# A full post-LN block (latent attention, mixing layer, top-2 expert FFN) written with hand-placed semaphores on five engine streams

A Trainium2 kernel in raw Bass, reviewed for correctness before it was run.

## The reference

~~~python
import numpy as np
import jax
import jax.numpy as jnp
def _softmax(x, axis=-1):
    return jax.nn.softmax(x, axis=axis)
def _gelu(x):
    return jax.nn.gelu(x, approximate=True)
def _silu(x):
    return jax.nn.silu(x)
def _sigmoid(x):
    return jax.nn.sigmoid(x)
def _layernorm(x, axis=-1, eps=1e-05):
    m = jnp.mean(x, axis=axis, keepdims=True)
    v = jnp.var(x, axis=axis, keepdims=True)
    return (x - m) / jnp.sqrt(v + eps)
def _scatter_add(tgt, idx, src, axis=0):
    return tgt.at[idx].add(src)
def _segment_sum(src, seg, n):
    return jax.ops.segment_sum(src, seg, n)
kernel_name = 'mk_seq_postln_d1_jaxref_r8_aeb6fc'
def setup_inputs(seed: int=0):
    np.random.seed(seed)
    _w = jnp.asarray
    def _L0_attn_setup():
        import jax, jax.numpy as jnp
        import numpy as np
        D_MODEL, N_HEADS, N_KV, HEAD_DIM, D_LAT = (128, 8, 2, 128, 32)
        N_REP = N_HEADS // N_KV
        B, T = (2, 256)
        key = jax.random.key(seed)
        ks = jax.random.split(key, 8)
        s = lambda fan_in: 1.0 / np.sqrt(fan_in)
        return {'x': jax.random.normal(ks[0], (B, T, D_MODEL), jnp.float32), 'wq': jax.random.normal(ks[1], (D_MODEL, N_HEADS * HEAD_DIM), jnp.float32) * s(D_MODEL), 'wk_down': jax.random.normal(ks[2], (D_MODEL, N_KV * D_LAT), jnp.float32) * s(D_MODEL), 'wv_down': jax.random.normal(ks[3], (D_MODEL, N_KV * D_LAT), jnp.float32) * s(D_MODEL), 'wk_up': jax.random.normal(ks[4], (D_LAT, HEAD_DIM), jnp.float32) * s(D_LAT), 'wv_up': jax.random.normal(ks[5], (D_LAT, HEAD_DIM), jnp.float32) * s(D_LAT), 'wo': jax.random.normal(ks[6], (N_HEADS * HEAD_DIM, D_MODEL), jnp.float32) * s(N_HEADS * HEAD_DIM)}
    _L0_attn_in = _L0_attn_setup()
    def _L0_ffn_setup():
        import jax, jax.numpy as jnp
        import numpy as np
        TOP_K = 2
        EPS = 1e-05
        def layer_norm(x, g, b):
            mu = jnp.mean(x, axis=-1, keepdims=True)
            var = jnp.mean(jnp.square(x - mu), axis=-1, keepdims=True)
            return (x - mu) * jax.lax.rsqrt(var + EPS) * g + b
        key = jax.random.key(seed)
        ks = jax.random.split(key, 12)
        B, S, D, F, E = (2, 256, 128, 512, 8)
        std = 0.02
        return {'x': jax.random.normal(ks[0], (B, S, D), jnp.float32), 'g1': jnp.ones((D,), jnp.float32), 'be1': jnp.zeros((D,), jnp.float32), 'mix_w': jax.random.normal(ks[1], (D, D), jnp.float32) * std, 'mix_b': jnp.zeros((D,), jnp.float32), 'g2': jnp.ones((D,), jnp.float32), 'be2': jnp.zeros((D,), jnp.float32), 'router_w': jax.random.normal(ks[2], (D, E), jnp.float32) * std, 'w1': jax.random.normal(ks[3], (E, D, F), jnp.float32) * std, 'b1': jnp.zeros((E, F), jnp.float32), 'w2': jax.random.normal(ks[4], (E, F, D), jnp.float32) * std, 'b2': jnp.zeros((E, D), jnp.float32)}
    _L0_ffn_in = _L0_ffn_setup()
    _d = {'L0_attn_x': _L0_attn_in['x'], 'L0_attn_wq': _L0_attn_in['wq'], 'L0_attn_wk_down': _L0_attn_in['wk_down'], 'L0_attn_wv_down': _L0_attn_in['wv_down'], 'L0_attn_wk_up': _L0_attn_in['wk_up'], 'L0_attn_wv_up': _L0_attn_in['wv_up'], 'L0_attn_wo': _L0_attn_in['wo'], 'L0_ffn_g1': _L0_ffn_in['g1'], 'L0_ffn_be1': _L0_ffn_in['be1'], 'L0_ffn_mix_w': _L0_ffn_in['mix_w'], 'L0_ffn_mix_b': _L0_ffn_in['mix_b'], 'L0_ffn_g2': _L0_ffn_in['g2'], 'L0_ffn_be2': _L0_ffn_in['be2'], 'L0_ffn_router_w': _L0_ffn_in['router_w'], 'L0_ffn_w1': _L0_ffn_in['w1'], 'L0_ffn_b1': _L0_ffn_in['b1'], 'L0_ffn_w2': _L0_ffn_in['w2'], 'L0_ffn_b2': _L0_ffn_in['b2']}
    _x0 = _d['L0_attn_x']
    _d['L0_attn_x'] = jax.random.normal(jax.random.fold_in(jax.random.key(seed), 1), (32, 256, 128), dtype=_x0.dtype)
    del _x0
    return _d
def reference(L0_attn_x, L0_attn_wq, L0_attn_wk_down, L0_attn_wv_down, L0_attn_wk_up, L0_attn_wv_up, L0_attn_wo, L0_ffn_g1, L0_ffn_be1, L0_ffn_mix_w, L0_ffn_mix_b, L0_ffn_g2, L0_ffn_be2, L0_ffn_router_w, L0_ffn_w1, L0_ffn_b1, L0_ffn_w2, L0_ffn_b2):
    def _L0_attn_ref(x, wq, wk_down, wv_down, wk_up, wv_up, wo):
        import jax, jax.numpy as jnp
        import numpy as np
        D_MODEL, N_HEADS, N_KV, HEAD_DIM, D_LAT = (128, 8, 2, 128, 32)
        N_REP = N_HEADS // N_KV
        B, T = (2, 256)
        Bq, Tq, _ = x.shape
        scale = HEAD_DIM ** (-0.5)
        q = (x @ wq).reshape(Bq, Tq, N_KV, N_REP, HEAD_DIM)
        k_lat = (x @ wk_down).reshape(Bq, Tq, N_KV, D_LAT)
        v_lat = (x @ wv_down).reshape(Bq, Tq, N_KV, D_LAT)
        k = jnp.einsum('bkhl,ld->bkhd', k_lat, wk_up)
        v = jnp.einsum('bkhl,ld->bkhd', v_lat, wv_up)
        scores = jnp.einsum('bqhrd,bkhd->bhrqk', q, k) * scale
        causal = jnp.tril(jnp.ones((Tq, Tq), dtype=bool))
        scores = jnp.where(causal, scores, jnp.finfo(scores.dtype).min)
        probs = jax.nn.softmax(scores, axis=-1)
        y = jnp.einsum('bhrqk,bkhd->bqhrd', probs, v)
        y = y.reshape(Bq, Tq, N_HEADS * HEAD_DIM)
        return y @ wo
    def _L0_ffn_ref(x, g1, be1, mix_w, mix_b, g2, be2, router_w, w1, b1, w2, b2):
        import jax, jax.numpy as jnp
        import numpy as np
        TOP_K = 2
        EPS = 1e-05
        def layer_norm(x, g, b):
            mu = jnp.mean(x, axis=-1, keepdims=True)
            var = jnp.mean(jnp.square(x - mu), axis=-1, keepdims=True)
            return (x - mu) * jax.lax.rsqrt(var + EPS) * g + b
        res = x
        n = layer_norm(x, g1, be1)
        x = res + n + (n @ mix_w + mix_b)
        res = x
        n = layer_norm(x, g2, be2)
        B, S, D = n.shape
        E = w1.shape[0]
        flat = n.reshape(-1, D)
        probs = jax.nn.softmax(flat @ router_w, axis=-1)
        topw, topi = jax.lax.top_k(probs, TOP_K)
        combine = jnp.sum(jax.nn.one_hot(topi, E, dtype=flat.dtype) * topw[..., None], axis=1)
        h = jax.nn.silu(jnp.einsum('td,edf->tef', flat, w1) + b1)
        y = jnp.einsum('tef,efd->ted', h, w2) + b2
        out = jnp.einsum('te,ted->td', combine, y)
        return res + out.reshape(B, S, D)
    x = L0_attn_x
    x = _layernorm(x + _L0_attn_ref(x, L0_attn_wq, L0_attn_wk_down, L0_attn_wv_down, L0_attn_wk_up, L0_attn_wv_up, L0_attn_wo), axis=-1)
    x = _layernorm(x + _L0_ffn_ref(x, L0_ffn_g1, L0_ffn_be1, L0_ffn_mix_w, L0_ffn_mix_b, L0_ffn_g2, L0_ffn_be2, L0_ffn_router_w, L0_ffn_w1, L0_ffn_b1, L0_ffn_w2, L0_ffn_b2), axis=-1)
    return x
_drawn_inputs = setup_inputs
def setup_inputs(seed=0):
    import zlib
    import numpy as np
    out = dict(_drawn_inputs(seed))
    spreads = {'L0_ffn_g1': (1.0, 0.2),
     'L0_ffn_be1': (0.0, 0.1),
     'L0_ffn_mix_b': (0.0, 0.1),
     'L0_ffn_g2': (1.0, 0.6),
     'L0_ffn_be2': (0.0, 0.8),
     'L0_ffn_b1': (0.0, 0.8),
     'L0_ffn_b2': (0.0, 0.8)}
    factors = {'L0_ffn_router_w': 7.694, 'L0_ffn_w1': 8.0, 'L0_ffn_w2': 8.0}
    for name, (base, spread) in spreads.items():
        noise = np.random.default_rng([zlib.crc32(name.encode()), seed]).standard_normal(out[name].shape)
        drawn = base * np.exp(spread * noise) if base else spread * noise
        out[name] = jnp.asarray(drawn.astype(out[name].dtype))
    for name, factor in factors.items():
        out[name] = (out[name] * factor).astype(out[name].dtype)
    return out
~~~

## The kernel

A first version; none has passed the check yet.

The kernel computes the whole layer in two phases over 32 batches. Phase one pipelines projection, causal attention, three of the four layer norms and the router logits across the engines, and phase two runs all eight experts weighted by a top-2 combine table. The latent up-projections, norm gains and biases are folded into weights during setup, and projections and scores use split hi/lo F32R operands to keep near-fp32 accuracy at F32R speed. Each engine walks the batches through `pairs_of`, peeling the edges and looping over pairs with counts computed from the batch number.

~~~python
from contextlib import ExitStack
import concourse.bass as bass
from concourse import mybir
F32 = mybir.dt.float32
F32R = mybir.dt.float32r
BF16 = mybir.dt.bfloat16
ALU = mybir.AluOpType
ACT = mybir.ActivationFunctionType
AX = mybir.AxisListType
P = 128
EPS = 1e-5
MASKED = -1e30
HEADS = 8
GROUPS = 2
REP = HEADS // GROUPS
LAT = 32
EXPERTS = 8
ACT_HEADS = (0, 2, 3, 5, 6)
class Batch:
    def __init__(self, pair, off, count):
        self.pair, self.off, self.count = pair, off, count
        self.parity = off % 2
    def shift(self, d):
        return Batch(self.pair, self.off + d, self.count)
    def exists(self):
        return not isinstance(self.pair, int) or 0 <= 2 * self.pair + self.off < self.count
    def n(self, per, k=0):
        if per == 0:
            return k
        return self.pair * (2 * per) + (self.off * per + k)
    def uses(self, per=16):
        return self.pair * per + (self.off // 2 + 1) * per
def wait(eng, sem, value):
    if not isinstance(value, int) or value > 0:
        eng.wait_ge(sem, value)
def wait_apart(eng, sem, value, apart):
    if not isinstance(value, int) or value > 0:
        eng.wait_ge(sem, value)
        eng.sem_inc(apart)
def pairs_of(eng, batches, step, before=1, after=2):
    for i in range(-before, 2):
        step(Batch(0, i, batches))
    with eng.Fori(1, batches // 2 - 1) as j:
        step(Batch(j, 0, batches))
        step(Batch(j, 1, batches))
    for i in range(batches - 2, batches + after):
        step(Batch(0, i, batches))
def build(nc, x, wq, wk_down, wv_down, wk_up, wv_up, wo, g1, be1, mix_w, mix_b, g2, be2, router_w, w1, b1, w2, b2, out):
    NB, T, D = x.shape
    F = w1.shape[2]
    FT = F // P
    QT = T // P
    assert D == P and QT == 2 and NB % 2 == 0 and FT == 4
    TILES = NB * QT
    SCALE = float(P) ** -0.5
    HB = HEADS
    x_t = x.rearrange("b (t p) d -> b p t d", p=P)
    out_t = out.rearrange("b (t p) d -> b p t d", p=P)
    x2_d = nc.dram_tensor("x2_scratch", [NB, P, QT, D], F32).ap()
    z2t_d = nc.dram_tensor("z2t_scratch", [NB, P, T], F32).ap()
    with ExitStack() as ctx:
        def sb(name, shape, dt=F32):
            return ctx.enter_context(nc.sbuf_tensor(name, shape, dt))
        def sem(name):
            return ctx.enter_context(nc.semaphore(name))
        bank = [ctx.enter_context(nc.psum_tensor(f"bank{i}", [P, 512], F32)) for i in range(8)]
        SC, PT, YL, PA, PC = bank[0:2], bank[2:4], bank[4:6], bank[6], bank[7]
        ident = sb("ident", [P, P])
        ident_bf = sb("ident_bf", [P, P], BF16)
        mask_bf = sb("mask_bf", [P, P], BF16)
        half_neg = sb("half_neg", [P, QT])
        iota_down = sb("iota_down", [P, EXPERTS])
        wq_sb = sb("wq_sb", [P, HEADS, P])
        wo_sb = sb("wo_sb", [P, HEADS, P])
        wkv_sb = sb("wkv_sb", [P, 2, GROUPS, LAT])
        up_sb = sb("up_sb", [LAT, 2, P])
        vec_sb = sb("vec_sb", [36, P])
        upT = sb("upT", [P, 2, LAT])
        wqT = sb("wqT", [P, HEADS, P])
        absq = sb("absq", [P, HEADS, LAT])
        wq_hi = sb("wq_hi", [P, HEADS, 3, LAT], F32R)
        wq_lo = sb("wq_lo", [P, HEADS, 3, LAT], F32R)
        wkv_hi = sb("wkv_hi", [P, GROUPS, 4, LAT], F32R)
        wkv_lo = sb("wkv_lo", [P, GROUPS, 4, LAT], F32R)
        wvo = sb("wvo", [P, GROUPS, P])
        vecT = sb("vecT", [P, 36])
        mix_sb = sb("mix_sb", [P, P])
        mixb_bc = sb("mixb_bc", [P, P])
        m1 = sb("m1", [P, P])
        c1 = sb("c1", [P, P])
        rw_sb = sb("rw_sb", [P, EXPERTS])
        rg = sb("rg", [P, EXPERTS])
        rb = sb("rb", [P, EXPERTS])
        bcol = sb("bcol", [P, 2, P])
        w1_sb = sb("w1_sb", [P, EXPERTS, F])
        w2_sb = sb("w2_sb", [P, EXPERTS, FT, D])
        b2_bc = sb("b2_bc", [P, EXPERTS, D])
        b1T = sb("b1T", [P, EXPERTS * FT])
        xq = sb("xq", [P, 2, QT, D])
        xr = sb("xr", [P, 2, QT, D])
        xT_hi = sb("xT_hi", [P, T], F32R)
        xT_lo = sb("xT_lo", [P, T], F32R)
        qs = sb("qs", [P, 2, HEADS, T], F32R)
        ks = sb("ks", [P, 2, GROUPS, T], F32R)
        vT = sb("vT", [P, GROUPS, T])
        v_sb = sb("v_sb", [P, 2, QT, GROUPS, LAT])
        negm = sb("negm", [P, 2, QT, HEADS])
        sums = sb("sums", [P, 2, QT, HEADS])
        recips = sb("recips", [P, 2, QT, HEADS])
        recb = sb("recb", [P, QT, HEADS, LAT])
        probs = sb("probs", [P, 4, 3 * P])
        probsT = sb("probsT", [P, 4, 3 * P])
        rs_sb = sb("rs_sb", [P, GROUPS, T])
        ylT = sb("ylT", [P, GROUPS, T])
        a_sb = sb("a_sb", [P, QT, D])
        st1 = sb("st1", [P, QT, 6])
        mv1 = sb("mv1", [P, QT, 2])
        ve1 = sb("ve1", [P, QT])
        r1 = sb("r1", [P, QT])
        u1 = sb("u1", [P, 3, QT])
        rr1 = sb("rr1", [P, QT])
        x1 = sb("x1", [P, QT, D])
        x1c = sb("x1c", [P, QT, D])
        x1T = sb("x1T", [P, T])
        x2 = sb("x2", [P, 2, QT, D])
        x12 = sb("x12", [P, 2, QT, D])
        st2 = sb("st2", [P, QT, 6])
        mv2 = sb("mv2", [P, QT, 2])
        ve2 = sb("ve2", [P, QT])
        r2 = sb("r2", [P, QT])
        z2 = sb("z2", [P, QT, D])
        z2T = sb("z2T", [P, 2, T])
        logits = sb("logits", [P, TILES, EXPERTS])
        rt = [sb(f"rt{i}", [P, TILES, EXPERTS]) for i in range(4)]
        rs1 = [sb(f"rs1_{i}", [P, TILES]) for i in range(4)]
        comb = sb("comb", [P, TILES, EXPERTS])
        zin = sb("zin", [P, 2, T])
        xin = sb("xin", [P, 2, QT, D])
        hT = sb("hT", [P, 2, FT, T])
        acc = sb("acc", [P, QT, D])
        st3 = sb("st3", [P, QT, 6])
        mv3 = sb("mv3", [P, QT, 2])
        ve3 = sb("ve3", [P, QT])
        r3 = sb("r3", [P, QT])
        o_sb = sb("o_sb", [P, 2, QT, D])
        names = ("w_in0 w_in1 w_in2 w_in3 w_in4 const_ready set_pe set_act set_dve xq_in0 xq_in1 xr_in0 xr_in1 "
                 "s1_pe s1_act s1_dve sc_done max_done exp_done pt_done pt_act pt_dve pv_done "
                 "s3_pe s3_act s3_dve s3_pool x2_out0 x2_out1 z_out0 z_out1 route_dve route_act "
                 "apart_pool apart_pe apart_dve zin0 zin1 xin0 xin1 h_done silu_done y_done acc_done fin_dve fin_pool o_out0 o_out1").split()
        S = {n: sem(n) for n in names}
        xq_in = [S["xq_in0"], S["xq_in1"]]
        xr_in = [S["xr_in0"], S["xr_in1"]]
        x2_out = [S["x2_out0"], S["x2_out1"]]
        z_out = [S["z_out0"], S["z_out1"]]
        zin_s = [S["zin0"], S["zin1"]]
        xin_s = [S["xin0"], S["xin1"]]
        o_out = [S["o_out0"], S["o_out1"]]
        w_in = [S[f"w_in{i}"] for i in range(5)]
        const_ready, set_pe, set_act, set_dve = (S[n] for n in "const_ready set_pe set_act set_dve".split())
        s1_pe, s1_act, s1_dve = S["s1_pe"], S["s1_act"], S["s1_dve"]
        sc_done, max_done, exp_done, pt_done, pv_done = (S[n] for n in "sc_done max_done exp_done pt_done pv_done".split())
        pt_act, pt_dve = S["pt_act"], S["pt_dve"]
        s3_pe, s3_act, s3_dve, s3_pool = (S[n] for n in "s3_pe s3_act s3_dve s3_pool".split())
        route_dve, route_act = S["route_dve"], S["route_act"]
        h_done, silu_done, y_done, acc_done = (S[n] for n in "h_done silu_done y_done acc_done".split())
        fin_dve, fin_pool = S["fin_dve"], S["fin_pool"]
        NA = len(ACT_HEADS)
        ND = HEADS - NA
        S1 = 7
        PE3, ACT3, DVE3, POOL3 = 6, 3, 14, 15
        SET_DVE = 15
        def copied(eng, b, h):
            if h in ACT_HEADS:
                wait(eng, pt_act, b.n(NA, sum(k <= h for k in ACT_HEADS)))
            else:
                wait(eng, pt_dve, b.n(ND, sum(k <= h and k not in ACT_HEADS for k in range(HEADS))))
        def lag(b, h, d):
            return (b, h - d) if h >= d else (b.shift(-1), h - d + HEADS)
        block = ctx.enter_context(nc.Block())
        @block.sync
        def _(sp):
            sp.dma_start(wq_sb[:], wq.rearrange("d (h k) -> d h k", h=HEADS)).then_inc(w_in[0], 16)
            sp.dma_start(up_sb[:, 0, :], wk_up).then_inc(w_in[0], 16)
            sp.dma_start(up_sb[:, 1, :], wv_up).then_inc(w_in[0], 16)
            sp.dma_start(wkv_sb[:, 0], wk_down.rearrange("d (g l) -> d g l", g=GROUPS)).then_inc(w_in[0], 16)
            sp.dma_start(wkv_sb[:, 1], wv_down.rearrange("d (g l) -> d g l", g=GROUPS)).then_inc(w_in[0], 16)
            sp.dma_start(wo_sb[:], wo.rearrange("(h k) d -> k h d", h=HEADS)).then_inc(w_in[1], 16)
            sp.dma_start(vec_sb[0:32, :], b1.rearrange("e (f p) -> (e f) p", p=P)).then_inc(w_in[2], 16)
            for n, v in enumerate((g1, be1, g2, be2)):
                sp.dma_start(vec_sb[32 + n:33 + n, :], v.rearrange("(a d) -> a d", a=1)).then_inc(w_in[2], 16)
            sp.dma_start(mix_sb[:], mix_w).then_inc(w_in[2], 16)
            sp.dma_start(mixb_bc[:], mix_b.partition_broadcast(P)).then_inc(w_in[2], 16)
            sp.dma_start(rw_sb[:], router_w).then_inc(w_in[2], 16)
            sp.dma_start(w1_sb[:], w1.rearrange("e d f -> d e f")).then_inc(w_in[3], 16)
            sp.dma_start(w2_sb[:], w2.rearrange("e (f p) d -> p e f d", p=P)).then_inc(w_in[4], 16)
            sp.dma_start(b2_bc[:], b2.partition_broadcast(P)).then_inc(w_in[4], 16)
            def step(i):
                c, p = i.shift(1), i.shift(1).parity
                if c.exists():
                    wait(sp, s1_pe, c.n(S1, 1 - 2 * S1))
                    sp.dma_start(xq[:, p], x_t[dyn(c)]).then_inc(xq_in[p], 16)
                c, p = i, i.parity
                if c.exists():
                    wait(sp, s3_dve, c.n(DVE3, 3 - 2 * DVE3))
                    sp.dma_start(xr[:, p], x_t[dyn(c)]).then_inc(xr_in[p], 16)
                c, p = i.shift(-2), i.parity
                if c.exists():
                    wait(sp, s3_pool, c.n(POOL3, 15))
                    sp.dma_start(x2_d[dyn(c)], x12[:, p]).then_inc(x2_out[p], 16)
                    wait(sp, s3_act, c.n(ACT3, 3))
                    sp.dma_start(z2t_d[dyn(c)], z2T[:, p]).then_inc(z_out[p], 16)
            def dyn(c):
                return c.n(1)
            pairs_of(sp, NB, step)
            for p in range(2):
                sp.wait_ge(x2_out[p], 16 * NB // 2)
                sp.wait_ge(z_out[p], 16 * NB // 2)
            def step(i):
                c, p = i.shift(1), i.shift(1).parity
                if c.exists():
                    wait(sp, y_done, c.n(EXPERTS, -EXPERTS))
                    sp.dma_start(zin[:, p], z2t_d[dyn(c)]).then_inc(zin_s[p], 16)
                    wait(sp, fin_dve, c.n(6, -6))
                    sp.dma_start(xin[:, p], x2_d[dyn(c)]).then_inc(xin_s[p], 16)
                c, p = i.shift(-1), i.shift(-1).parity
                if c.exists():
                    wait(sp, fin_dve, c.n(6, 6))
                    sp.dma_start(out_t[dyn(c)], o_sb[:, p]).then_inc(o_out[p], 16)
            pairs_of(sp, NB, step, after=1)
            for p in range(2):
                sp.wait_ge(o_out[p], 16 * NB // 2)
        @block.gpsimd
        def _(pool):
            pool.memset(ident[:], 0.0).then_inc(const_ready, 1)
            pool.memset(mask_bf[:], 0.0).then_inc(const_ready, 1)
            pool.memset(half_neg[:], -0.5).then_inc(const_ready, 1)
            pool.iota(iota_down[:], pattern=[[-1, EXPERTS]], base=EXPERTS, channel_multiplier=0,
                      allow_small_or_imprecise_dtypes=True).then_inc(const_ready, 1)
            pool.wait_ge(const_ready, 4)
            pool.affine_select(out=ident[:], in_=ident[:], compare_op=ALU.not_equal, fill=1.0,
                               base=0, pattern=[[-1, P]], channel_multiplier=1).then_inc(const_ready, 1)
            pool.affine_select(out=mask_bf[:], in_=mask_bf[:], compare_op=ALU.is_ge, fill=MASKED,
                               base=0, pattern=[[-1, P]], channel_multiplier=1).then_inc(const_ready, 1)
            pool.wait_ge(const_ready, 6)
            pool.tensor_copy(ident_bf[:], ident[:]).then_inc(const_ready, 1)
            def wait(eng, sem, value):
                wait_apart(eng, sem, value, S["apart_pool"])
            def step(i):
                c = i.shift(-1)
                if c.exists():
                    def then(ins, k):
                        ins.then_inc(s3_pool, 1)
                    wait(pool, s3_dve, c.n(DVE3, 1))
                    wait(pool, s3_pe, c.n(PE3, 1 - PE3))
                    then(pool.tensor_copy(recb[:], recips[:, c.parity].unsqueeze(3).broadcast_to([P, QT, HEADS, LAT])), 0)
                    wait(pool, s3_dve, c.n(DVE3, 7))
                    then(pool.tensor_scalar(ve1[:], mv1[:, :, 1], EPS, None, ALU.add, ALU.bypass), 1)
                    wait(pool, s3_pool, c.n(POOL3, 2))
                    then(pool.tensor_tensor(r1[:], ve1[:], half_neg[:], ALU.pow), 2)
                    wait(pool, s3_pool, c.n(POOL3, 3))
                    for t in range(QT):
                        then(pool.tensor_scalar(x1[:, t], a_sb[:, t], mv1[:, t, 0:1], r1[:, t:t + 1],
                                                ALU.subtract, ALU.mult), 3 + t)
                    wait(pool, s3_pool, c.n(POOL3, 5))
                    then(pool.tensor_tensor(x1c[:], x1[:], c1[:].unsqueeze(1).broadcast_to([P, QT, D]), ALU.add), 5)
                    then(pool.tensor_tensor(u1[:, 0], mv1[:, :, 1], r1[:], ALU.mult), 6)
                    wait(pool, s3_pool, c.n(POOL3, 7))
                    then(pool.tensor_tensor(u1[:, 1], u1[:, 0], r1[:], ALU.mult), 7)
                    wait(pool, s3_pool, c.n(POOL3, 8))
                    then(pool.tensor_scalar(u1[:, 2], u1[:, 1], EPS, None, ALU.add, ALU.bypass), 8)
                    wait(pool, s3_pool, c.n(POOL3, 9))
                    then(pool.tensor_tensor(rr1[:], u1[:, 2], half_neg[:], ALU.pow), 9)
                    wait(pool, s3_dve, c.n(DVE3, 13))
                    then(pool.tensor_scalar(ve2[:], mv2[:, :, 1], EPS, None, ALU.add, ALU.bypass), 10)
                    wait(pool, s3_pool, c.n(POOL3, 11))
                    then(pool.tensor_tensor(r2[:], ve2[:], half_neg[:], ALU.pow), 11)
                    wait(pool, s3_pool, c.n(POOL3, 12))
                    for t in range(QT):
                        then(pool.tensor_scalar(z2[:, t], x2[:, c.parity, t], mv2[:, t, 0:1], r2[:, t:t + 1],
                                                ALU.subtract, ALU.mult), 12 + t)
                    wait(pool, x2_out[c.parity], c.uses() - 16)
                    then(pool.tensor_tensor(x12[:, c.parity], x1[:], x2[:, c.parity], ALU.add), 15)
            pairs_of(pool, NB, step)
            def step(i):
                if i.exists():
                    wait(pool, fin_dve, i.n(6, 4))
                    pool.tensor_scalar(ve3[:], mv3[:, :, 1], EPS, None, ALU.add, ALU.bypass).then_inc(fin_pool, 1)
                    wait(pool, fin_pool, i.n(2, 1))
                    pool.tensor_tensor(r3[:], ve3[:], half_neg[:], ALU.pow).then_inc(fin_pool, 1)
            pairs_of(pool, NB, step, before=0, after=0)
        @block.tensor
        def _(pe):
            mm = nc.tensor.matmul
            tr = nc.tensor.transpose
            pe.wait_ge(w_in[0], 80)
            pe.wait_ge(const_ready, 7)
            for n in range(2):
                ins = tr(bank[0][:, n * LAT:(n + 1) * LAT], up_sb[:, n, :], ident[0:LAT, 0:LAT])
            ins.then_inc(set_pe, 1)
            for h in range(HEADS):
                ins = tr(bank[1 + h // 4][:, (h % 4) * P:(h % 4 + 1) * P], wq_sb[:, h, :], ident[:])
            ins.then_inc(set_pe, 1)
            pe.wait_ge(w_in[2], 16 * 8)
            tr(bank[3][:, 0:36], vec_sb[:], ident[0:36, 0:36]).then_inc(set_pe, 1)
            pe.wait_ge(set_act, 2)
            for h in range(HEADS):
                ins = mm(bank[4][:, h * LAT:(h + 1) * LAT], wqT[:, h, :], upT[:, 0, :], start=True, stop=True)
            ins.then_inc(set_pe, 1)
            pe.wait_ge(w_in[1], 16)
            for h in range(HEADS):
                g, r = divmod(h, REP)
                ins = mm(bank[5][LAT * r:LAT * (r + 1), g * P:(g + 1) * P], upT[:, 1, :], wo_sb[:, h, :],
                         start=True, stop=True)
            ins.then_inc(set_pe, 1)
            pe.wait_ge(set_dve, 8)
            mm(bank[6][:, 0:P], bcol[:, 0, :], mix_sb[:], start=True, stop=True)
            mm(bank[6][:, P:P + EXPERTS], bcol[:, 1, :], rw_sb[:], start=True, stop=True).then_inc(set_pe, 1)
            pe.wait_ge(w_in[3], 16)
            for e in range(EXPERTS):
                for f in range(FT):
                    ins = mm(bank[7][:, e * FT + f:e * FT + f + 1], w1_sb[:, e, f * P:(f + 1) * P], vecT[:, 35:36],
                             start=True, stop=True)
            ins.then_inc(set_pe, 1)
            pe.wait_ge(set_act, 3)
            pe.wait_ge(set_dve, SET_DVE)
            def scores(b, h):
                g, p, bk = h // REP, b.parity, SC[h % 2]
                if h == 0:
                    wait(pe, s1_dve, b.n(S1, 2))
                if h % 2 == 0:
                    wait(pe, s1_act, b.n(S1, 4 + h // 2))
                    wait(pe, s1_dve, b.n(S1, 3 + h // 2))
                wait(pe, exp_done, b.n(HB, h - 1))
                for t in range(QT):
                    mm(bk[:, t * T:(t + 1) * T], qs[0:96, p, h, t * P:(t + 1) * P], ks[0:96, p, g, :],
                       start=True, stop=False, skip_group_check=True)
                    ins = mm(bk[:, t * T + t * P:t * T + (t + 1) * P], ident_bf[:], mask_bf[:],
                             start=False, stop=True, skip_group_check=True)
                ins.then_inc(sc_done, 1)
            def transpose_probs(b, h):
                wait(pe, exp_done, b.n(HB, h + 1))
                bb, hh = lag(b, h, 2)
                copied(pe, bb, hh)
                for n in range(3):
                    ins = tr(PT[h % 2][:, n * P:(n + 1) * P], probs[:, h % 4, (0, 1, 2)[n] * P:((0, 1, 2)[n] + 1) * P],
                             ident[:])
                ins.then_inc(pt_done, 1)
            def values(b, h):
                g, r = divmod(h, REP)
                p = b.parity
                copied(pe, b, h)
                if h == 0:
                    wait(pe, s1_dve, b.n(S1, 7))
                    wait(pe, s3_dve, b.n(DVE3, 2 - 2 * DVE3))
                o = YL[p][LAT * r:LAT * (r + 1), :]
                pt = probsT[:, h % 4, :]
                mm(o[:, g * T:(g + 1) * T], v_sb[:, p, 0, g, :], pt[:, 0:T], start=True, stop=False,
                   skip_group_check=True)
                mm(o[:, g * T + P:(g + 1) * T], v_sb[:, p, 1, g, :], pt[:, T:T + P], start=False, stop=True,
                   skip_group_check=True).then_inc(pv_done, 1)
            def s1(c, h):
                if not c.exists() or h > 6:
                    return
                p = c.parity
                if h == 0:
                    wait(pe, s1_dve, c.n(S1))
                    wait(pe, xq_in[p], c.uses())
                    for t in range(QT):
                        ins = tr(PA[:, t * P:(t + 1) * P], xq[:, p, t], ident[:])
                elif h == 6:
                    wait(pe, s1_act, c.n(S1, 7))
                    wait_apart(pe, s1_dve, c.n(S1, 6), S["apart_pe"])
                    for t in range(QT):
                        for g in range(GROUPS):
                            k = (t * GROUPS + g) * LAT
                            ins = tr(PA[:, k:k + LAT], vT[96:128, g, t * P:(t + 1) * P], ident[96:128, 96:128])
                else:
                    hi, lo = (wkv_hi, wkv_lo) if h == 1 else (wq_hi, wq_lo)
                    rows = 4 * LAT if h == 1 else 3 * LAT
                    wait(pe, s1_act, c.n(S1, 1 if h == 1 else h + 1))
                    wait(pe, s1_dve, c.n(S1, h))
                    for n in range(2):
                        j = n if h == 1 else 2 * (h - 2) + n
                        o = PA[0:rows, n * T:(n + 1) * T]
                        w_hi, w_lo = (w[:, j].rearrange("p r l -> p (r l)") for w in (hi, lo))
                        mm(o, w_hi, xT_hi[:], start=True, stop=False)
                        mm(o, w_hi, xT_lo[:], start=False, stop=False)
                        ins = mm(o, w_lo, xT_hi[:], start=False, stop=True)
                ins.then_inc(s1_pe, 1)
            def s3(b, h):
                c = b.shift(-2) if h <= 2 else b.shift(-1)
                if not c.exists():
                    return
                p = c.parity
                if h == 3:
                    wait(pe, s3_pool, c.n(POOL3, 1))
                    wait(pe, s3_dve, c.n(DVE3))
                    for g in range(GROUPS):
                        for t in range(QT):
                            ins = tr(PC[:, (g * QT + t) * P:(g * QT + t + 1) * P],
                                     recb[:, t, g * REP:(g + 1) * REP].rearrange("p h l -> p (h l)"),
                                     ident[:])
                elif h == 4:
                    wait(pe, s3_dve, c.n(DVE3, 2))
                    for t in range(QT):
                        for g in range(GROUPS):
                            ins = mm(PC[:, t * P:(t + 1) * P], ylT[:, g, t * P:(t + 1) * P], wvo[:, g, :],
                                     start=g == 0, stop=g == GROUPS - 1)
                elif h == 6:
                    wait(pe, s3_pool, c.n(POOL3, 5))
                    for t in range(QT):
                        ins = tr(PC[:, t * P:(t + 1) * P], x1[:, t], ident[:])
                elif h == 7:
                    wait(pe, s3_act, c.n(ACT3, 2))
                    for t in range(QT):
                        ins = mm(PC[:, t * P:(t + 1) * P], x1T[:, t * P:(t + 1) * P], m1[:], start=True, stop=True)
                elif h == 1:
                    wait(pe, s3_pool, c.n(POOL3, 14))
                    for t in range(QT):
                        ins = tr(PC[:, t * P:(t + 1) * P], z2[:, t], ident[:])
                elif h == 2:
                    wait(pe, s3_act, c.n(ACT3, 3))
                    for t in range(QT):
                        ins = mm(PC[:, t * EXPERTS:(t + 1) * EXPERTS], z2T[:, p, t * P:(t + 1) * P], rg[:],
                                 start=True, stop=True)
                else:
                    return
                ins.then_inc(s3_pe, 1)
            def step(b):
                for h in range(HEADS):
                    if b.exists():
                        scores(b, h)
                    bb, hh = lag(b, h, 2)
                    if bb.exists():
                        transpose_probs(bb, hh)
                    bb, hh = lag(b, h, 3)
                    if bb.exists():
                        values(bb, hh)
                    s1(b.shift(1), h)
                    s3(b, h)
            pairs_of(pe, NB, step)
            pe.wait_ge(route_dve, 1)
            pe.wait_ge(w_in[4], 32)
            pe.wait_ge(s3_dve, DVE3 * NB)
            def up(b, e):
                p = b.parity
                if e == 0:
                    wait(pe, zin_s[p], b.uses())
                for f in range(FT):
                    if f % 2 == 0:
                        wait(pe, silu_done, b.n(EXPERTS * FT, FT * (e - 2) + f + 2))
                    o = bank[2 * (e % 2) + f // 2]
                    ins = mm(o[:, (f % 2) * T:(f % 2 + 1) * T], w1_sb[:, e, f * P:(f + 1) * P], zin[:, p],
                             start=True, stop=True)
                    if f % 2:
                        ins.then_inc(h_done, 1)
            def down(b, e):
                wait(pe, acc_done, b.n(4 * EXPERTS, 4 * (e - 1)))
                wait(pe, silu_done, b.n(EXPERTS * FT, FT * (e + 1)))
                for t in range(QT):
                    for f in range(FT):
                        ins = mm(bank[4 + e % 2][:, t * P:(t + 1) * P], hT[:, e % 2, f, t * P:(t + 1) * P],
                                 w2_sb[:, e, f, :], start=f == 0, stop=f == FT - 1)
                ins.then_inc(y_done, 1)
            def step(b):
                for e in range(EXPERTS):
                    if b.exists():
                        up(b, e)
                    bb, ee = lag(b, e, 1)
                    if bb.exists():
                        down(bb, ee)
                    if not b.exists():
                        return
            pairs_of(pe, NB, step, before=0, after=1)
        @block.scalar
        def _(act):
            cp = nc.scalar.copy
            act.wait_ge(set_pe, 1)
            cp(upT[:].rearrange("p n l -> p (n l)"), bank[0][:, 0:2 * LAT]).then_inc(set_act, 1)
            act.wait_ge(set_pe, 2)
            cp(wqT[:, 0:4].rearrange("p h k -> p (h k)"), bank[1][:])
            cp(wqT[:, 4:8].rearrange("p h k -> p (h k)"), bank[2][:]).then_inc(set_act, 1)
            act.wait_ge(set_pe, 5)
            cp(wvo[:].rearrange("p g k -> p (g k)"), bank[5][:, 0:2 * P]).then_inc(set_act, 1)
            act.wait_ge(set_dve, SET_DVE)
            def exps(b, h):
                p, bk = b.parity, SC[h % 2]
                wait(act, max_done, b.n(HB, h + 1))
                wait(act, pt_done, b.n(HB, h - 3))
                for t in range(QT):
                    ins = nc.scalar.activation(probs[:, h % 4, t * P:(t + 1 + t) * P], bk[:, t * T:t * T + (t + 1) * P],
                                               ACT.Exp, bias=negm[:, p, t, h:h + 1], accum_out=sums[:, p, t, h:h + 1])
                ins.then_inc(exp_done, 1)
            def copy_probs(b, h):
                if h in ACT_HEADS:
                    wait(act, pt_done, b.n(HB, h + 1))
                    wait(act, pv_done, b.n(HB, h - 3))
                    cp(probsT[:, h % 4, :], PT[h % 2][:, 0:3 * P]).then_inc(pt_act, 1)
            def s1(c, h):
                if not c.exists() or h > 5:
                    return
                p = c.parity
                wait(act, s1_pe, c.n(S1, h + 1))
                if h == 0:
                    cp(xT_hi[:], PA[:, 0:T]).then_inc(s1_act, 1)
                elif h == 1:
                    cp(ks[0:96, p].rearrange("p g t -> p (g t)"), PA[0:96, :]).then_inc(s1_act, 1)
                    cp(vT[96:128].rearrange("p g t -> p (g t)"), PA[96:128, :]).then_inc(s1_act, 1)
                else:
                    j = 2 * (h - 2)
                    cp(qs[0:96, p, j:j + 2].rearrange("p h t -> p (h t)"), PA[0:96, :]).then_inc(s1_act, 1)
            def s3(b, h):
                c = b.shift(-2) if h <= 2 else b.shift(-1)
                if not c.exists():
                    return
                if h == 3:
                    wait(act, s3_pe, c.n(PE3, 1))
                    cp(rs_sb[:].rearrange("p g t -> p (g t)"), PC[:, :]).then_inc(s3_act, 1)
                elif h == 6:
                    wait(act, s3_pe, c.n(PE3, 3))
                    cp(x1T[:], PC[:, 0:T]).then_inc(s3_act, 1)
                elif h == 1:
                    wait(act, s3_pe, c.n(PE3, 5))
                    wait(act, z_out[c.parity], c.uses() - 16 if not isinstance(c.pair, int) else c.uses() - 16)
                    cp(z2T[:, c.parity], PC[:, 0:T]).then_inc(s3_act, 1)
            def step(b):
                for h in range(HEADS):
                    if b.exists():
                        exps(b, h)
                    s1(b.shift(1), h)
                    bb, hh = lag(b, h, 2)
                    if bb.exists():
                        copy_probs(bb, hh)
                    s3(b, h)
            pairs_of(act, NB, step)
            act.wait_ge(route_dve, 2)
            nc.scalar.activation(rt[1][:], rt[0][:], ACT.Exp).then_inc(route_act, 1)
            def step(b):
                for e in range(EXPERTS):
                    for f in range(FT):
                        if f % 2 == 0:
                            wait(act, h_done, b.n(EXPERTS * FT // 2, (e * FT + f) // 2 + 1))
                        if f == 0:
                            wait(act, y_done, b.n(EXPERTS, e - 1))
                        k = e * FT + f
                        nc.scalar.activation(hT[:, e % 2, f, :], bank[2 * (e % 2) + f // 2][:, (f % 2) * T:(f % 2 + 1) * T],
                                             ACT.Silu, bias=b1T[:, k:k + 1]).then_inc(silu_done, 1)
            pairs_of(act, NB, step, before=0, after=0)
        @block.vector
        def _(dve):
            v = nc.vector
            links = [0]
            def link(ins):
                links[0] += 1
                ins.then_inc(set_dve, 1)
                dve.wait_ge(set_dve, links[0])
            dve.wait_ge(set_pe, 3)
            link(v.tensor_copy(vecT[:], bank[3][:, 0:36]))
            link(v.tensor_tensor(mix_sb[:], mix_sb[:], ident[:], ALU.add))
            link(v.tensor_scalar(m1[:], mix_sb[:], vecT[:, 32:33], None, ALU.mult))
            link(v.tensor_scalar(rg[:], rw_sb[:], vecT[:, 34:35], None, ALU.mult))
            link(v.memset(bcol[:], 1.0))
            link(v.tensor_scalar(bcol[:, 0, :], bcol[:, 0, :], vecT[:, 33:34], None, ALU.mult))
            link(v.tensor_scalar(bcol[:, 1, :], bcol[:, 1, :], vecT[:, 35:36], None, ALU.mult))
            link(v.tensor_copy(wkv_hi[:, :, 0:3, :], wkv_sb[:, 0].unsqueeze(2).broadcast_to([P, GROUPS, 3, LAT])))
            v.tensor_copy(wkv_hi[:, :, 3, :], wkv_sb[:, 1])
            link(v.tensor_tensor(wkv_lo[:, :, 0:3, :], wkv_sb[:, 0].unsqueeze(2).broadcast_to([P, GROUPS, 3, LAT]),
                                 wkv_hi[:, :, 0:3, :], ALU.subtract))
            link(v.tensor_tensor(wkv_lo[:, :, 3, :], wkv_sb[:, 1], wkv_hi[:, :, 3, :], ALU.subtract))
            dve.wait_ge(set_pe, 4)
            link(v.tensor_scalar(absq[:].rearrange("p h l -> p (h l)"), bank[4][:, 0:HEADS * LAT], SCALE, None, ALU.mult))
            link(v.tensor_copy(wq_hi[:], absq[:].unsqueeze(2).broadcast_to([P, HEADS, 3, LAT])))
            link(v.tensor_tensor(wq_lo[:], absq[:].unsqueeze(2).broadcast_to([P, HEADS, 3, LAT]), wq_hi[:], ALU.subtract))
            dve.wait_ge(set_pe, 6)
            v.tensor_tensor(c1[:], bank[6][:, 0:P], mixb_bc[:], ALU.add)
            link(v.tensor_copy(rb[:], bank[6][:, P:P + EXPERTS]))
            dve.wait_ge(set_pe, 7)
            v.tensor_tensor(b1T[:], bank[7][:, 0:32], vecT[:, 0:32], ALU.add)
            link(v.tensor_scalar(w1_sb[:], w1_sb[:], vecT[:, 34:35], None, ALU.mult))
            assert links[0] == SET_DVE, links[0]
            def maxes(b, h):
                p, bk = b.parity, SC[h % 2]
                wait(dve, sc_done, b.n(HB, h + 1))
                for t in range(QT):
                    ins = v.tensor_reduce(negm[:, p, t, h:h + 1], bk[:, t * T:t * T + (t + 1) * P], axis=AX.X,
                                          op=ALU.max, negate=True)
                ins.then_inc(max_done, 1)
            def copy_probs(b, h):
                if h not in ACT_HEADS:
                    wait(dve, pt_done, b.n(HB, h + 1))
                    wait(dve, pv_done, b.n(HB, h - 3))
                    v.tensor_copy(probsT[:, h % 4, :], PT[h % 2][:, 0:3 * P]).then_inc(pt_dve, 1)
            def s1(c, h):
                if not c.exists() or h > 6:
                    return
                p = c.parity
                if h == 0:
                    wait(dve, s1_act, c.n(S1, 1))
                    ins = v.tensor_tensor(xT_lo[:], PA[:, 0:T], xT_hi[:], ALU.subtract)
                elif h == 1:
                    wait(dve, s1_act, c.n(S1, 3))
                    k = ks[64:96, p].rearrange("p g t -> p (g t)")
                    ins = v.tensor_tensor(k, PA[64:96, :], k, ALU.subtract)
                elif h == 6:
                    wait(dve, s1_pe, c.n(S1, 7))
                    ins = v.tensor_copy(v_sb[:, p].rearrange("p t g l -> p (t g l)"), PA[:, 0:QT * GROUPS * LAT])
                else:
                    wait(dve, s1_act, c.n(S1, h + 2))
                    j = 2 * (h - 2)
                    q = qs[32:64, p, j:j + 2].rearrange("p h t -> p (h t)")
                    ins = v.tensor_tensor(q, PA[32:64, :], q, ALU.subtract)
                ins.then_inc(s1_dve, 1)
            def s3(b, h):
                c = b.shift(-2) if h <= 2 else b.shift(-1)
                if not c.exists():
                    return
                p = c.parity
                def done(ins):
                    ins.then_inc(s3_dve, 1)
                def stats(src, st, mv, first):
                    wait(dve, s3_dve, c.n(DVE3, first))
                    for t in range(QT):
                        done(v.bn_stats(st[:, t], src[:, t]))
                    wait_apart(dve, s3_dve, c.n(DVE3, first + 2), S["apart_dve"])
                    for t in range(QT):
                        done(v.bn_aggr(mv[:, t], st[:, t]))
                if h == 3:
                    wait(dve, exp_done, c.n(HB, HEADS))
                    done(v.reciprocal(recips[:, p], sums[:, p]))
                elif h == 4:
                    wait(dve, s3_act, c.n(ACT3, 1))
                    wait(dve, pv_done, c.n(HB, HEADS))
                    done(v.tensor_tensor(ylT[:].rearrange("p g t -> p (g t)"), YL[p][:, :],
                                         rs_sb[:].rearrange("p g t -> p (g t)"), ALU.mult))
                elif h == 5:
                    wait(dve, s3_pe, c.n(PE3, 2))
                    wait(dve, xr_in[p], c.uses())
                    done(v.tensor_tensor(a_sb[:], PC[:, 0:T].rearrange("p (t d) -> p t d", t=QT), xr[:, p], ALU.add))
                    stats(a_sb, st1, mv1, 3)
                elif h == 0:
                    wait(dve, s3_pe, c.n(PE3, 4))
                    wait(dve, s3_pool, c.n(POOL3, 10))
                    wait(dve, s3_pool, c.n(POOL3, 15 - POOL3))
                    for t in range(QT):
                        done(v.scalar_tensor_tensor(x2[:, p, t], PC[:, t * P:(t + 1) * P], rr1[:, t:t + 1],
                                                    x1c[:, t], ALU.mult, ALU.add))
                    stats(x2[:, p], st2, mv2, 9)
                elif h == 2:
                    wait(dve, s3_pe, c.n(PE3, 6))
                    tile = c.n(QT)
                    done(v.tensor_tensor(logits[:, bass.ds(tile, QT), :],
                                         PC[:, 0:QT * EXPERTS].rearrange("p (t e) -> p t e", t=QT),
                                         rb[:].unsqueeze(1).broadcast_to([P, QT, EXPERTS]), ALU.add))
            def step(b):
                for h in range(HEADS):
                    if b.exists():
                        maxes(b, h)
                    s1(b.shift(1), h)
                    bb, hh = lag(b, h, 2)
                    if bb.exists():
                        copy_probs(bb, hh)
                    s3(b, h)
            pairs_of(dve, NB, step)
            routed = [0]
            def route(ins):
                routed[0] += 1
                ins.then_inc(route_dve, 1)
                dve.wait_ge(route_dve, routed[0])
            full = [P, TILES, EXPERTS]
            down8 = iota_down[:].unsqueeze(1).broadcast_to(full)
            over = lambda t: t[:].unsqueeze(2).broadcast_to(full)
            dve.wait_ge(s3_dve, DVE3 * NB)
            route(v.tensor_reduce(rs1[0][:], logits[:], axis=AX.X, op=ALU.max))
            route(v.tensor_tensor(rt[0][:], logits[:], over(rs1[0]), ALU.subtract))
            dve.wait_ge(route_act, 1)
            route(v.tensor_reduce(rs1[1][:], rt[1][:], axis=AX.X, op=ALU.add))
            route(v.reciprocal(rs1[2][:], rs1[1][:]))
            route(v.tensor_tensor(rt[1][:], rt[1][:], over(rs1[2]), ALU.mult))
            for n in range(2):
                route(v.tensor_reduce(rs1[0][:], rt[1][:], axis=AX.X, op=ALU.max))
                route(v.tensor_tensor(rt[0][:], rt[1][:], over(rs1[0]), ALU.is_equal))
                route(v.tensor_tensor(rt[0][:], rt[0][:], down8, ALU.mult))
                route(v.tensor_reduce(rs1[3][:], rt[0][:], axis=AX.X, op=ALU.max))
                route(v.tensor_tensor(rt[2 + n][:], down8, over(rs1[3]), ALU.is_equal))
                if n == 0:
                    route(v.tensor_tensor(comb[:], rt[2][:], over(rs1[0]), ALU.mult))
                    route(v.scalar_tensor_tensor(rt[1][:], rt[2][:], -2.0, rt[1][:], ALU.mult, ALU.add))
                else:
                    route(v.tensor_tensor(rt[3][:], rt[3][:], over(rs1[0]), ALU.mult))
                    route(v.tensor_tensor(comb[:], comb[:], rt[3][:], ALU.add))
            dve.wait_ge(w_in[4], 32)
            def step(b):
                if not b.exists():
                    return
                p = b.parity
                for e in range(EXPERTS):
                    for half in range(2):
                        if half:
                            wait(dve, y_done, b.n(EXPERTS, e + 1))
                        elif e == 0:
                            wait(dve, xin_s[p], b.uses())
                            wait(dve, fin_dve, b.n(6))
                        wait(dve, acc_done, b.n(4 * EXPERTS, 4 * e + 2 * half))
                        for t in range(QT):
                            weight = comb[:, bass.ds(b.n(QT, t), 1), e]
                            src = bank[4 + e % 2][:, t * P:(t + 1) * P] if half else b2_bc[:, e, :]
                            base = xin[:, p, t] if e == 0 and not half else acc[:, t]
                            v.scalar_tensor_tensor(acc[:, t], src, weight, base, ALU.mult, ALU.add).then_inc(acc_done, 1)
                wait(dve, acc_done, b.n(4 * EXPERTS, 4 * EXPERTS))
                for t in range(QT):
                    v.bn_stats(st3[:, t], acc[:, t]).then_inc(fin_dve, 1)
                wait_apart(dve, fin_dve, b.n(6, 2), S["apart_dve"])
                for t in range(QT):
                    v.bn_aggr(mv3[:, t], st3[:, t]).then_inc(fin_dve, 1)
                wait(dve, fin_pool, b.n(2, 2))
                wait(dve, o_out[p], b.uses() - 16)
                for t in range(QT):
                    v.tensor_scalar(o_sb[:, p, t], acc[:, t], mv3[:, t, 0:1], r3[:, t:t + 1],
                                    ALU.subtract, ALU.mult).then_inc(fin_dve, 1)
            pairs_of(dve, NB, step, before=0, after=0)
_INS = ['L0_attn_x', 'L0_attn_wq', 'L0_attn_wk_down', 'L0_attn_wv_down', 'L0_attn_wk_up', 'L0_attn_wv_up', 'L0_attn_wo',
        'L0_ffn_g1', 'L0_ffn_be1', 'L0_ffn_mix_w', 'L0_ffn_mix_b', 'L0_ffn_g2', 'L0_ffn_be2', 'L0_ffn_router_w',
        'L0_ffn_w1', 'L0_ffn_b1', 'L0_ffn_w2', 'L0_ffn_b2']
def kernel(**inputs):
    import numpy as np
    import concourse.bacc as bacc
    from concourse.bass_utils import run_bass_kernel_spmd
    nc = bacc.Bacc("TRN2", target_bir_lowering=False, num_devices=1)
    arrays, args = {}, []
    for name in _INS:
        a = np.ascontiguousarray(inputs[name])
        arrays[f"in_{name}"] = a
        args.append(nc.dram_tensor(f"in_{name}", a.shape, mybir.dt.from_np(a.dtype), kind="ExternalInput").ap())
    shape = inputs["L0_attn_x"].shape
    args.append(nc.dram_tensor("out_0", shape, F32, kind="ExternalOutput").ap())
    build(nc, *args)
    r = run_bass_kernel_spmd(nc, [arrays], core_ids=[0])
    return r.results[0]["out_0"]
~~~

## The check

The check is the build for the chip, then a run in the instruction-level simulator with its race detector on. The run must end, and the outputs must be finite and agree with the reference within bounds. The ways it can end:

A. it passes
B. a data race: two accesses to the same memory (SBUF, PSUM or DRAM) that nothing orders, a PSUM bank conflict among them
C. a semaphore race: a wait that different increments can meet, or an increment or clear that is not ordered with a wait and can change what the wait sees
D. deadlock or hang: instructions wait on each other for ever, whether the build finds the cycle, the simulator stops, or the run times out
E. NaN or inf turns up in an output or on the way
F. wrong values: finite, but they differ from the reference by more than the check allows
G. a read of memory that was never written or still holds another tile's data, or an access out of bounds
H. the build refuses the kernel: no space, an operand or instruction that the hardware rules do not allow, or a check of the builder such as low-precision accumulation
I. the chip stops the program with an error

## The review, before the run

**Counts per batch.** `s1_pe`, `s1_act` and `s1_dve` each get 7, matching `S1`. `s3_pe` gets 6, `s3_act` 3 and `s3_dve` 1+1+1+4+2+4+1 = 14. `s3_pool` gets 15, because the labels passed to `then` skip 14 and are unused. Setup has 15 `link` calls, as asserted. In phase two, `h_done` gets 16, `silu_done` 32, `y_done` 8, `acc_done` 32, `fin_dve` 6 and `fin_pool` 2. Every `n(per, k)` in a wait on these semaphores uses these numbers. Step b finishes stages 0–2 of batch b-2 before it starts stage 3 of b-1, so the s3 counts stay monotonic.

**Loop edges.** The static steps and `Fori(1, 15)` cover batches 0–31 once. Dynamic shifts reach only batches 0 to 30, so `exists()` returning true there is right. The smallest dynamic wait is 0, for example `c.uses() - 16` at batch 0.

**PSUM.**
- SC: scores wait `exp_done` at 8b+h-1, so exp of head h-2 is done, and that follows its max.
- PT: the transpose waits for the copy of head h-2. The `pt_act` and `pt_dve` counts (5 and 3) are inclusive.
- YL: two banks by parity; `values` waits `s3_dve` at 14(b-2)+2, the previous `ylT` read.
- PA: DVE waits for the ACT copy before it reads, and PE waits for both. The PSUM page of the Trainium skill makes even two reads of one bank and quadrant collide; these are serial.
- PC: six PE writes per batch, each behind the previous reader. Stage 3 waits `c.n(DVE3)`, the last logits read.
- Phase two: banks 0–3 wait silu of e-2, and banks 4–5 wait `4 * (e - 1)` accumulations.

Accumulation groups are contiguous in PE order, so a later `start=True` clears only the bits of finished groups. This follows the zero-region rule on the same page.

**SBUF reuse.** `probs` waits `pt_done` of head h-4 and `probsT` waits `pv_done` of h-4. `qs`, `ks` and `v_sb` are rewritten only after an `s1_pe` count that PE reaches past its last read of batch c-2. `recb` waits `c.n(PE3, 1 - PE3)`. `x1`, `x1c`, `rr1`, `mv1` and `mv2` are guarded through `s3_dve` 7 and `s3_pool` 10. Same-engine reads after writes have explicit waits, for example in `stats` and `route`.

**DMA.** Each parity semaphore has at most one transfer in flight. `xq` waits for the c-2 transposes, `xr` for the c-2 add and `zin` for the c-2 downs. `x12` and `z2T` wait for the c-2 stores. The shared `w_in` semaphores are awaited only at their totals (80, 16, 128, 16, 32). Scratch reads follow waits for 256 per parity.

**Deadlock.** PE at head h needs ACT and DVE work from an earlier iteration or from earlier in the same one. Stage 3 needs DVE's reciprocal, which needs `s1` of the same h, issued first on PE. The stream in `block.sync` blocks on batch b-2 output only after issuing the `xq` that PE needs next. No cycle found.

**Layout and uninitialised reads.** `qs` is [hi, lo, hi] and `ks` is [hi, hi, lo]. Three probability blocks give k0×(q0,q1) and k1×q1, as `values` uses them. YL, PC and PA are fully written before full reads. SBUF use is about 150 KiB per partition.

**Numerics.** The folding matches: `x1` has zero mean and variance v·r1², so `rr1` is right. The mask stays finite at -1e30. Ties in top-2 go to the lowest index through `iota_down`. A near-tie flip is possible but unlikely at this accuracy.

**Least trusted.** The builder's view of unusual operands deserves the least trust: `comb[:, bass.ds(b.n(QT, t), 1), e]` as a register-addressed scalar pointer, Pool `ALU.pow`, F32R matmuls with 96 rows, and a transpose from partitions 96–127. The TensorE page of the Trainium skill lists 96 as a legal start. Nothing in the code shows the others refused.

Chances: A 0.64, B 0.08, C 0.03, D 0.04, E 0.02, F 0.06, G 0.02, H 0.10, I 0.01.

Forecast: A

## The result

The version passed the check.

## Why

One run is shown and it passed. No earlier try and no run with a part left out is shown. The orderings below are read from the code, and the run is consistent with them.

**SC banks.** `scores` waits `exp_done` at `b.n(HB, h - 1)`, so heads up to h-2 have been exponentiated before PE rewrites `SC[h % 2]`. The max of head h-2 is covered too, because `exps` waits `max_done` first. With `h - 2` in that wait, other waits would still cover many heads, but at head 0 of batch 1 nothing would keep PE from writing the bank while ACT still read head 6 of batch 0.

**Mask add.** For each `t` the score matmul and the `ident_bf`/`mask_bf` matmul are adjacent in PE order. The second `t` uses `start=True`, which clears the written-bits of the whole bank over the quadrants it writes. By then the group of the first `t` is finished. If both score matmuls came first and the mask matmuls after, the first tile's mask matmul would find its bits clear and overwrite the diagonal scores instead of adding. The values would be finite and wrong.

**PA.** Each stage has one PE write and its readers in series. DVE waits the ACT count (`c.n(S1, h + 2)` for the q heads), and PE waits `s1_act` and `s1_dve` before its next write (`s1_dve` alone at h = 0, since no ACT copy reads stage 6). Stage 1 raises `s1_act` twice, for `ks` and `vT`, so the q copies reach counts 4 to 7. Had the copy of `vT` carried no increment, the waits for count 3 in the first batch (DVE at h = 1, PE at h = 2) could not be met, since ACT's next increment needs the PE write at h = 2, and PE would block there.

**PC.** Six PE writes per batch share one bank. The first waits `c.n(DVE3)`, which is the logits read of the batch before. The stage order makes that read come earlier: `s3(b, 2)` serves batch b-2 and `s3(b, 3)` serves batch b-1.

**Per-batch totals.** `DVE3` is 1+1+1+4+2+4+1 = 14 and `POOL3` is 15. The second argument of `then` is unused, so its jump from 13 to 15 changes nothing. With a total of 14 for Pool, later `s3_pool` thresholds would fall short by about one per batch passed, and readers could start early.

**Phase change.** SP waits `16 * NB // 2` = 256 on each parity of `x2_out` and `z_out` before it reads the scratch tensors. Each parity has 16 stores of 16. PE waits `route_dve` and `DVE3 * NB` before it takes banks 0 to 5 for the experts.

**Expert banks.** `up` waits `FT * (e - 2) + f + 2`, so the two halves that last filled that bank have passed Silu. `down` waits `4 * (e - 1)`, which covers the four adds of expert e-2. `hT` is rewritten only after `y_done` reaches `e - 1`.

**Setup writes without an increment.** `v.tensor_copy(wkv_hi[:, :, 3, :], wkv_sb[:, 1])`, `c1` and `b1T` carry none. Each is followed by a linked DVE instruction, and every reader comes after that instruction's wait or after a later count.

**Values.** `x1` has zero mean, so `rr1` from `mv1` and `r1` gives the second norm. `qs` as [hi, lo, hi] against `ks` as [hi, hi, lo] keeps three of the four product terms.

The run does not settle how near the result came to the bound, nor why the builder accepts each unusual operand. The slips named here were not run.

## On a chip

Three unincremented DVE setup writes rely on a later linked instruction of the same engine and the wait on its increment or on a later count. Top-2 selection runs on the ScalarE `Exp` result, whose table error on the chip could move a near-tie. How F32R rounding on the chip treats the hi/lo split rests on nothing shown.

## The review in hindsight

The forecast was right. The deciding step was counting the increments of every semaphore against the per-batch constants, then following each PSUM bank from its last reader to its next writer. The check that `exists()` may return true for dynamic batches, since shifts reach only 0 to 30, closed the loop edges.

One sentence passed over the writes that carry no increment: "Same-engine reads after writes have explicit waits". The copy of `wkv_sb[:, 1]` into `wkv_hi[:, :, 3, :]` has no increment of its own. Its DVE reader relies on the linked `wkv_lo[:, :, 0:3, :]` subtraction and its wait, which stand between the two. The unincremented `c1` and `b1T` writes were not discussed either.

The `wait_apart` helper was also passed over. Its `apart_*` semaphores are raised and never awaited, so they can block nothing. The largest doubt, 0.10 on the builder refusing an operand, was stated as unproven and the run removed it.

## What to carry to other kernels

In a kernel with hand-placed semaphores, recount the increments per trip from the instructions, not from labels or constants, and compare them with every wait that scales by that count. For each reused PSUM bank, name the last reader and find the wait that covers it. When groups share a bank and quadrant, check that each finishes before the next `start=True`, since that clears the written-bits of the whole bank there. Look separately at instructions that carry no increment, and find the later linked instruction their readers depend on.
